# A change to a kernel

A Trainium2 kernel in raw Bass. Each change is traced through the code before it is run; then its result is given, and at the end why.

## The inputs

From the reference program:

~~~python
kernel_name = 'mk_adaln_ffn_d2_seqx_r4_790d44'
~~~

The reference program's inputs, by name, type and shape:

~~~text
x: float32 [4, 512, 512]
fside_BxSxS_0: float32 [4, 512, 512]
cond_512: float32 [4, 128]
L0_cond_w: float32 [512]
L0_cond_u: float32 [512]
L0_ffn_router_scale: float32 [512]
L0_ffn_gate_w: float32 [512, 8]
L0_ffn_gate_up: float32 [8, 512, 1024]
L0_ffn_down: float32 [8, 512, 512]
L0_ffn_per_expert_scale: float32 [8]
L1_cond_w: float32 [512]
L1_cond_u: float32 [512]
L1_ffn_Wg: float32 [512, 8]
L1_ffn_w1: float32 [8, 512, 2048]
L1_ffn_w2: float32 [8, 2048, 512]
~~~

## The kernel

This version passes the check below. Parts that the changes do not touch are left out, as marked.

~~~python
from contextlib import ExitStack
import numpy as np
import concourse.bass as bass
from concourse import mybir
F32 = mybir.dt.float32
F32R = mybir.dt.float32r
BF16 = mybir.dt.bfloat16
I32 = mybir.dt.int32
U32 = mybir.dt.uint32
ALU = mybir.AluOpType
ACT = mybir.ActivationFunctionType
AX = mybir.AxisListType
P = 128
B, T, D = 4, 512, 512
S = B * T
NT = S // P
KD = D // P
TB = T // P
E = 8
NQ = B * KD
F0 = 512
F1 = 2048
CAP = 640
NG = 40
NTAB = NG + 4
# ... lines 26 to 32 left out
NTX = CAP // P
# ... lines 34 to 38 left out
XRD = 2
# ... lines 40 to 43 left out
ROUTE = ((0, 0, NT), (1, 0, NT // 2), (1, NT // 2, NT))
def static_wait(eng, sem, value):
    if isinstance(value, int) and value <= 0:
        return
    eng.wait_ge(sem, value)
def adaln_moe_kernel(nc, x, fs_t, params, rowpar, gu, dn, wc, out):
    ctx = ExitStack()
    with ctx:
        def sb(name, shape, dt):
            return ctx.enter_context(nc.sbuf_tensor(name, shape, dt))
        def sem(name):
            return ctx.enter_context(nc.semaphore(name))
# ... lines 56 to 58 left out
        ratio_d = nc.dram_tensor("ratio_d", (NQ, P, TB, P), F32, kind="Internal").ap()
# ... lines 60 to 64 left out
        iota_t = sb("iota_t", [P, NTAB], F32)
# ... lines 66 to 74 left out
        prel = sb("prel", [P, 2, NT], F32)
        wpart = sb("wpart", [P, 3, 2, NT], BF16)
# ... lines 77 to 101 left out
        top = sb("top", [P, NT, E], F32)
# ... lines 103 to 111 left out
        ends = sb("ends", [P, E], F32)
        base = sb("base", [P, E], F32)
        eidf = sb("eidf", [P, NTAB], F32)
        eidi = sb("eidi", [P, NTAB], I32)
        chgi = sb("chgi", [P, NTAB], I32)
        vali = sb("vali", [P, NTAB], I32)
        moref = sb("moref", [P, 3, E + 1], F32)
        more = sb("more", [P, 3, E + 1], I32)
        slotf = sb("slotf", [P, 2, NT], F32)
        kept = sb("kept", [P, 2, NT], F32)
        wtok = sb("wtok", [P, 2, NT], F32)
# ... lines 123 to 127 left out
        def at(kb, name, shape, dt):
            nbytes = int(np.prod(shape[1:])) * (2 if dt == BF16 else 4)
            off = int(kb * 1024)
            assert arena0 + off + nbytes <= nc.sbuf_usable_end, (name, off + nbytes, nc.sbuf_usable_end - arena0)
            return nc.alloc_sbuf_tensor_at(name, shape, dt, offset=arena0 + off)
# ... lines 133 to 137 left out
        a_at = 72
        cA = {}
        for n, deep in (("kT", 2), ("e1", 2), ("e20", 2), ("e21", 2), ("ek", 2), ("ekv", 2), ("nb", 2), ("db", 2),
# ... lines 141 to 147 stand in the diff
        def place_of(w, n):
            return w[:, bass.ds(n, 1), :, :].rearrange("p o k f -> p (o k) f")
        wplace = cmp_m[:, :, :].rearrange("p e j -> p (e j)")[:, 0:NTAB].bitcast(I32)
# ... lines 151 to 157 left out
        rgu = [at(124 + 16 * i, f"rgu{i}", [P, KD, 2 * F0], F32) for i in range(2)]
        rdn = [at(156 + 8 * i, f"rdn{i}", [P, KD, D], F32) for i in range(2)]
        cD = {n: at(172 + 2 * i, "D_" + n, [P, T], F32)
# ... lines 161 to 167 stand in the diff
                    at(kb + 11, f"idxv{l}", [P, 2, NT, 2, NG], BF16), at(kb + 16, f"wtsv{l}", [P, 2, NT, 3, NG], BF16))
        ohlo, ohhi, idxv, wtsv = zip(tables(0, 0), tables(32, 1))
        XTh = at(64, "XTh", [P, 2, KD, CAP], F32R)
        XTl = at(84, "XTl", [P, 2, KD, CAP], F32R)
        hth = [at(112 + 3 * i, f"hth{i}", [P, W4 + WB], F32R) for i in range(2)]
        htl = [at(118 + 3 * i, f"htl{i}", [P, W4 + WB], F32R) for i in range(2)]
# ... lines 174 to 181 stand in the diff
            return w[p][:, KD * HC:].rearrange("p (s d) -> p s d", s=2)
        bank = [ctx.enter_context(nc.psum_tensor(f"bank{i}", [P, 512], F32)) for i in range(8)]
        dec = bank[7][:, 0:2 * B * KD].rearrange("p (l b c) -> p l b c", l=2, b=B)
        TR = [bank[0], bank[1]]
        HTB = [bank[2], bank[3]]
# ... lines 187 to 191 left out
        TXS = [bank[7], bank[6]]
        def quad(bk):
            return bk[:, :].rearrange("p (k f) -> p k f", k=4)
        s_par = sem("params_in")
        s_x = sem("x_in")
        s_zero = sem("zero_made")
# ... lines 198 to 203 stand in the diff
        s_vset = sem("vector_setup_steps")
        s_aset = sem("scalar_setup_steps")
# ... lines 206 to 218 left out
        s_ht, s_hte, s_lg = sem("h_turned"), sem("h_turned_copied"), sem("logits")
# ... lines 220 to 237 left out
        c_ekv, c_nf, c_nb, c_df, c_db = (sem("D_" + n) for n in ("ekv", "nf", "nb", "df", "db"))
        c_dd, c_dv, c_s1, c_s2, c_den = (sem("D_" + n) for n in ("dd", "dv", "s1", "s2", "den"))
        c_num, c_rat, c_tr, c_rt, c_out = (sem("D_" + n) for n in ("num", "rat", "tr", "rt", "ratio_stored"))
        e_x = [sem(f"E_x1_in{i}") for i in range(8)]
        e_r = [sem(f"E_ratio_in{i}") for i in range(8)]
        e_sg, e_h = sem("E_sigmoid"), sem("E_h")
        f_xg = [sem(f"F_rows_in{i}") for i in range(NTX)]
        f_w = [sem(f"F_weights_in{i}") for i in range(2)]
        f_wh1, f_wl1 = sem("F_w1_hi"), sem("F_w1_lo")
        f_wh2, f_wl2 = sem("F_w2_hi"), sem("F_w2_lo")
# ... lines 248 to 251 left out
        end_c = [sem(f"routing_ended{l}") for l in range(2)]
        end_d = sem("layer0_ended")
        end_f = sem("layer1_ended")
        def stage_ended(eng, s, of=5):
            eng.drain().then_inc(s, 1)
            eng.wait_ge(s, of)
        block = ctx.enter_context(nc.Block())
        @block.sync
        def _(sp):
# ... lines 261 to 286 left out
            sp.wait_ge(s_zero, 1)
            for l in range(2):
# ... lines 289 to 295 stand in the diff
                sp.dma_start(hbuf[0][bass.ds(b * T, T), :].rearrange("(j p) d -> p j d", p=P),
                             h_rows[:, bass.ds(b * TB, TB), :]).then_inc(s_hs[0], 16)
            def stage_a(b):
# ... lines 299 to 311 stand in the diff
                sp.wait_ge(s_euo[p], 16 * NQ // 2)
            sp.wait_ge(s_zout, 16 * NZ)
            sp.wait_ge(s_hs[0], 16 * B)
            stage_ended(sp, end_c[0])
            def load_gu(t, p):
                e = sp.value_load(eidi[0:1, bass.ds(t, 1)], min_val=0, max_val=E - 1)
                c = sp.value_load(chgi[0:1, bass.ds(t, 1)], min_val=0, max_val=1)
                static_wait(sp, d_lgu, t - 1)
# ... lines 320 to 322 left out
            def load_dn(t, p):
                e = sp.value_load(eidi[0:1, bass.ds(t, 1)], min_val=0, max_val=E - 1)
                c = sp.value_load(chgi[0:1, bass.ds(t, 1)], min_val=0, max_val=1)
                static_wait(sp, d_ldn, t - 1)
# ... lines 327 to 332 stand in the diff
            load_dn(1, 1)
            for n, src in (("kT", fs_t), ("ek", ek_d), ("e21", eu_d)):
                sp.dma_start(cD[n][:, :], src[0]).then_inc(c_in, 16)
# ... lines 336 to 338 left out
            def stage_d(i, more_chunks):
                for p in range(2):
                    if p == 1 and more_chunks:
                        sp.wait_ge(c_num, i + 1)
                        sp.wait_ge(c_db, i + 1)
                        for n, src in (("kT", fs_t), ("ek", ek_d), ("e21", eu_d)):
                            sp.dma_start(cD[n][:, :], src[i + 1]).then_inc(c_in, 16)
# ... lines 346 to 349 left out
            with sp.Fori(NQ - 1, NG // 2 - 1) as i:
                stage_d(i, False)
            for p in range(2):
# ... lines 353 to 365 stand in the diff
                sp.wait_ge(e_h, j + 1)
# ... lines 367 to 379 stand in the diff
            for p in range(2):
                sp.wait_ge(f_w[p], 16 * NGRP)
            stage_ended(sp, end_f)
            sp.wait_ge(f_yo, 16 * NG)
        @block.gpsimd
        def _(pl):
# ... lines 386 to 394 left out
            pl.wait_ge(s_const, 7)
# ... lines 396 to 399 left out
            g.tensor_copy(iota_t[:, :], iota_i[:, 0:NTAB]).then_inc(s_const, 1)
# ... lines 401 to 414 left out
            def stage_a(b, first):
                for ct in range(KD):
                    p, q = ct % 2, b * KD + ct
                    pl.wait_ge(s_dd, q + 1)
                    static_wait(pl, s_num, q - 1)
# ... lines 420 to 423 left out
                    pl.wait_ge(s_nb, q + 1)
                    g.tensor_tensor(cA["nf"][:, ct, :], cA["nf"][:, ct, :], cA["nb"][:, p, :], ALU.add)\
                     .then_inc(s_s1, 1)
                    pl.wait_ge(s_db, q + 1)
                    g.tensor_tensor(cA["df"][:, ct, :], cA["df"][:, ct, :], cA["db"][:, p, :], ALU.add)\
                     .then_inc(s_s2, 1)
                    pl.wait_ge(s_s2, q + 1)
# ... lines 431 to 433 left out
            with pl.Fori(1, B) as b:
                stage_a(b, False)
# ... lines 436 to 441 stand in the diff
                if t >= XRD:
                    pl.wait_ge(d_tx, t - XRD + 1)
                g.indirect_dma_start(xr[n][:, :], None, hbuf[0][:, :],
                                     bass.IndirectOffsetOnAxis(idx[0][:, t:t + 1], 0),
                                     bounds_check=HROWS - 1, oob_is_err=False).then_inc(d_xr[n], 16)
            def scatter_d(t):
                pl.wait_ge(d_ye, t + 1)
                if t >= 1:
                    pl.wait_ge(d_yo, 16 * t)
                g.indirect_dma_start(out[:, :], bass.IndirectOffsetOnAxis(idx[0][:, t:t + 1], 0), yb[t % 2][:, :], None,
                                     bounds_check=HROWS - 1, oob_is_err=True, compute_op=ALU.add).then_inc(d_yo, 16)
            for t in range(XRD):
                gather_d(t)
            def lo_dn(t, p):
                c = pl.value_load(chgi[0:1, bass.ds(t, 1)], min_val=0, max_val=1)
                pl.wait_ge(d_hdn, t + 1)
                static_wait(pl, d_ldn, t)
# ... lines 459 to 489 stand in the diff
            scatter_d(NG - 2)
# ... lines 491 to 498 stand in the diff
                        pl.wait_ge(f_tx, NTX * (e - 1) + j + 1)
                    g.indirect_dma_start(xg[j][:, :], None, hbuf[1][:, :],
                                         bass.IndirectOffsetOnAxis(idx[1][:, NTX * e + j:NTX * e + j + 1], 0),
                                         bounds_check=HROWS - 1, oob_is_err=False).then_inc(f_xg[j], 16)
            def scatter_f(e, j):
                t = NTX * e + j
                static_wait(pl, f_yo, 16 * t)
# ... lines 506 to 518 stand in the diff
                if g4 == 0 and e + 1 < E:
                    gather_f(e + 1)
                added = range(4 * g4, min(4 * g4 + 4, NTX)) if e >= 1 else ()
# ... lines 522 to 538 left out
            pl.wait_ge(f_yo, 16 * NG)
            stage_ended(pl, end_f)
        @block.scalar
        def _(act):
# ... lines 543 to 548 left out
            act.wait_ge(s_aset, 3)
            s.activation(dcy[:, :, :], ew[:, :, :], ACT.Exp, scale=-1.0).then_inc(s_aset, 1)
# ... lines 551 to 557 stand in the diff
                     .then_inc(s_sq, 1)
            def exps(b, ct):
                p, q = ct % 2, b * KD + ct
                act.wait_ge(s_kin[p], 16 * (2 * b + ct // 2 + 1))
                static_wait(act, s_ekv, q - 1)
                s.activation(cA["e1"][:, p, :], cA["kT"][:, p, :], ACT.Exp).then_inc(s_e1, 1)
                static_wait(act, s_dd, q - 1)
                s.activation(cA["e20"][:, p, :], cA["kT"][:, p, :], ACT.Exp,
                             bias=u_col[0][:, ct:ct + 1]).then_inc(s_e20, 1)
                static_wait(act, s_euo[p], 16 * (2 * b + ct // 2))
                s.activation(cA["e21"][:, p, :], cA["kT"][:, p, :], ACT.Exp,
                             bias=u_col[1][:, ct:ct + 1]).then_inc(s_e21, 1)
            def first_inverse(q, n):
                act.wait_ge(s_dm, q + 1)
                s.activation(cA["r0"][:, n, :], cA["dd"][:, n, :], ACT.Ln).then_inc(s_ln, 1)
# ... lines 573 to 578 stand in the diff
                    if not isinstance(b, int) or q >= 2:
# ... lines 580 to 582 left out
                    if isinstance(b, int) and q == 3:
                        act.wait_ge(s_x, 16 * B)
# ... lines 585 to 587 left out
            stage_a(0)
# ... lines 589 to 594 stand in the diff
                route_tile(0, j, j)
            def softmax(n):
# ... lines 597 to 607 stand in the diff
                static_wait(act, d_gu, t - 1)
                static_wait(act, d_hgu, t)
                s.activation(tick[0:1, 1:2], tick[0:1, 0:1], ACT.Copy)
# ... lines 611 to 613 left out
                s.activation(tick[0:1, 2:3], tick[0:1, 0:1], ACT.Copy).then_inc(d_hgu, 1)
            def hi_dn(t, p, n_in):
                c = act.value_load(chgi[0:1, bass.ds(t, 1)], min_val=0, max_val=1)
                act.wait_ge(d_rdn[p], 16 * n_in)
                static_wait(act, d_dn, t - 1)
                static_wait(act, d_hdn, t)
# ... lines 620 to 623 left out
                s.activation(tick[0:1, 4:5], tick[0:1, 0:1], ACT.Copy).then_inc(d_hdn, 1)
            def hi_x(t, p):
                act.wait_ge(d_tx, t + 1)
                s.activation(xth[p][:, :, :], quad(TX), ACT.Copy).then_inc(d_xh, 1)
# ... lines 628 to 637 left out
            def stage_d(i, first, turn, nxt=True):
                for p in range(2):
# ... lines 640 to 649 left out
                    if p == 0 and turn:
                        act.wait_ge(c_tr, i - 1)
                        s.activation(rtb[:, :, :], quad(TRD), ACT.Copy).then_inc(c_rt, 1)
                        act.wait_ge(c_rt, i - 1)
                        act.dma_start(ratio_d[i - 2], rtb[:, :, :]).then_inc(c_out, 16)
                    hi_dn(t + 1, 1 - p, i + 1 + p)
                    if p == 1 and turn:
                        act.wait_ge(c_out, 16 * (i - 1))
# ... lines 658 to 665 left out
            for j in range(NT):
                act.wait_ge(e_x[j % 8], 16 * (j // 8 + 1))
                if j >= 2:
                    act.wait_ge(e_h, j - 1)
                s.activation(sgx[j % 2][:, :], xin[j % 8][:, :], ACT.Sigmoid).then_inc(e_sg, 1)
                if j >= 1:
                    route_tile(1, j - 1, j - 1)
# ... lines 673 to 695 stand in the diff
            for G in range(NGRP):
# ... lines 697 to 714 left out
                if g == 3:
                    act.wait_ge(f_y, 4 * G + 4)
                    static_wait(act, f_yo, 16 * NTX * e)
                    for j in range(NTX):
                        s.activation(yo[j][:, :], bank[j][:, :], ACT.Copy,
                                     scale=wts[1][:, NTX * e + j:NTX * e + j + 1]).then_inc(f_ye, 1)
            stage_ended(act, end_f)
        @block.tensor
        def _(pe):
# ... lines 724 to 728 left out
            def turn_h(l, j):
                static_wait(pe, s_hte, NT * l + j - 1)
                turn_rows(HTB[j % 2], lambda k: h_rows[:, j, k * P:(k + 1) * P]).then_inc(s_ht, 1)
            def logits(l, j):
                pe.wait_ge(s_hte, NT * l + j + 1)
# ... lines 734 to 740 stand in the diff
            pe.wait_ge(s_vset, 15)
            for q in range(NQ + 8):
                if 7 <= q < NT + 7:
                    pe.wait_ge(s_h, (q - 7) // TB * KD + KD)
                    turn_h(0, q - 7)
                if 2 <= q < NQ + 2:
                    pe.wait_ge(s_rat, q - 1)
                    static_wait(pe, s_h, q - 3)
# ... lines 749 to 751 left out
            def ranks(n):
                l, j0, j1 = ROUTE[n]
# ... lines 754 to 765 left out
            def slot_tokens(n):
                l, j0, j1 = ROUTE[n]
                for k in range(2):
                    pe.wait_ge(s_oh, 2 * n + k + 1)
                    for j in range(j0, j1):
                        last = m.matmul(IDXB[l], ohlo[l][:, k, j, :],
                                        idxv[l][:, k, j, :, :].rearrange("p n g -> p (n g)"),
                                        start=(j0 == 0 and k == 0 and j == 0), stop=(j1 == NT and k == 1 and j == NT - 1),
# ... lines 774 to 792 stand in the diff
                turn_rows(TX, lambda k: xr[n][:, k * P:(k + 1) * P]).then_inc(d_tx, 1)
# ... lines 794 to 817 left out
            def down(t, p, some, n):
                pe.wait_ge(d_al, t + 1)
                pe.wait_ge(d_ldn, t + 1)
# ... lines 821 to 826 stand in the diff
                even = row_tile(t)
# ... lines 828 to 832 left out
                if turn:
                    pe.wait_ge(c_rat, i - 1)
                    turn_rows(TRD, lambda j: cD["rat"][:, j * P:(j + 1) * P]).then_inc(c_tr, 1)
# ... lines 836 to 848 left out
            for j in range(NT + 1):
# ... lines 850 to 853 left out
                    logits(1, j - 1)
# ... lines 855 to 864 stand in the diff
                turn_rows(txb, lambda k: xg[n][:, k * P:(k + 1) * P]).then_inc(f_tx, 1)
            def hidden1(f, sub, wp, xp, four, five, not_four):
# ... lines 867 to 873 left out
                with pe.If(five):
                    static_wait(pe, f_hl, 2 * f)
                    part(1, W3, WB)
                static_wait(pe, f_hl, 2 * f - 1)
# ... lines 878 to 898 left out
            def row_counts(e):
                return [pe.value_load(more[0:1, n, bass.ds(e, 1)], min_val=0, max_val=1) for n in range(3)]
            for st in range(NTX):
# ... lines 902 to 907 stand in the diff
                for q in range(4):
# ... lines 909 to 917 left out
                    if ahead and after:
                        pe.wait_ge(f_xl, NTX * (e + 2))
# ... lines 920 to 924 left out
                    if q == 0:
                        pe.wait_ge(f_wl2, 2 * G + 1)
                    if q == 2:
                        pe.wait_ge(f_wl2, 2 * G + 2)
# ... lines 929 to 937 left out
        def _(dve):
# ... lines 939 to 955 left out
            def scan(dst, src, d, reverse):
                st = slice(None, None, -1) if reverse else slice(None)
# ... lines 958 to 978 left out
                v.tensor_tensor(cA["nf"][:, ct, :], cA["nf"][:, ct, :], cA["dv"][:, ct % 2, :], ALU.add)\
# ... lines 980 to 985 left out
                v.tensor_tensor(cA["nf"][:, ct, :], cA["nf"][:, ct, :], cA["r0"][:, ct, :], ALU.mult).then_inc(s_a, 1)
# ... lines 987 to 1021 left out
            def link(ins):
                steps[0] += 1
                ins.then_inc(s_vr, 1)
                dve.wait_ge(s_vr, steps[0])
            def over_e(a):
                return a.unsqueeze(2).to_broadcast([P, a.shape[1], E])
            def choose(n):
                l, j0, j1 = ROUTE[n]
                js, nj = slice(j0, j1), j1 - j0
# ... lines 1031 to 1057 left out
                v.tensor_tensor(msk[:, js, :], oh[:, 0, js, :], oh[:, 1, js, :], ALU.add).then_inc(s_mk, 1)
            def place(n):
                l, j0, j1 = ROUTE[n]
                js = slice(j0, j1)
                dve.wait_ge(s_rk, n + 1)
                rank = RK[:, j0 * E:j1 * E].rearrange("p (j e) -> p j e", e=E)
                if l == 0:
# ... lines 1065 to 1071 left out
                    link(v.tensor_tensor(pos[:, :, :], rank, base[:, :].unsqueeze(1).to_broadcast([P, NT, E]), ALU.add))
                    link(v.tensor_tensor(cmp_t[:, :, :], ends[:, :].unsqueeze(1).to_broadcast([P, NTAB, E]),
                                         iota_t[:, :].unsqueeze(2).to_broadcast([P, NTAB, E]), ALU.is_le))
# ... lines 1075 to 1090 stand in the diff
                    link(v.memset(moref[:, :, :], 0.0))
                    for n in range(2):
                        last = v.tensor_scalar(moref[:, n, 0:E], TOT[:, 0:E], float(LIM[n]), None, ALU.is_gt)
# ... lines 1094 to 1100 stand in the diff
                link(v.tensor_reduce(slotf[:, :, js], tmp8[:, :, js, :], AX.X, ALU.add))
                if l == 1:
                    link(v.tensor_scalar(kept[:, :, js], slotf[:, :, js], float(CAP), None, ALU.is_lt))
# ... lines 1104 to 1110 left out
            def one_hots(n):
                l, j0, j1 = ROUTE[n]
                js, nj = slice(j0, j1), j1 - j0
# ... lines 1114 to 1123 left out
                for k in range(2):
# ... lines 1125 to 1129 left out
                    v.tensor_tensor(ohlo[l][:, k, js, :], lof[:, k, js].unsqueeze(2).to_broadcast([P, nj, P]),
                                    iota_c[:, :].unsqueeze(1).to_broadcast([P, nj, P]), ALU.is_equal)\
                     .then_inc(s_oh, 1)
            def tokens_of_slots(l):
# ... lines 1134 to 1140 stand in the diff
                    link(v.reciprocal(wsum[:, :], wsum[:, :]))
                    pes = rowp[:, B * P:B * P + E].unsqueeze(1).to_broadcast([P, NT, E])
                    for k in range(2):
                        last = v.tensor_tensor(tmp8[:, k, :, :], oh[:, k, :, :], pes, ALU.mult)
                    link(last)
                    link(v.tensor_reduce(pesk[:, :, :], tmp8[:, :, :, :], AX.X, ALU.add))
                    for k in range(2):
                        last = v.tensor_tensor(wtok[:, k, :], top[:, :, k], wsum[:, :], ALU.mult)
                    link(last)
# ... lines 1150 to 1176 stand in the diff
                if half == 0:
                    dve.wait_ge(d_hgu, t + 1)
                static_wait(dve, d_lgu, t)
# ... lines 1180 to 1190 left out
            def terms(q):
                dve.wait_ge(c_in, 48 * (q + 1))
                v.tensor_tensor(cD["df"][:, :], cD["ek"][:, :], cD["kT"][:, :], ALU.mult).then_inc(c_ekv, 1)
                static_wait(dve, c_dm, q)
                v.scalar_tensor_tensor(cD["dd"][:, :], cD["e21"][:, :], E30, cD["ek"][:, :],
                                       ALU.min, ALU.subtract).then_inc(c_dd, 1)
# ... lines 1197 to 1202 left out
            def scans_den(q):
                d = dec[:, 1, :, :].rearrange("p b c -> p (b c)")[:, bass.ds(q, 1)]
                dve.wait_ge(c_nb, q + 1)
                scan(cD["df"], cD["ek"], d, False).then_inc(c_df, 1)
                scan(cD["db"], cD["ek"], d, True).then_inc(c_db, 1)
            def num(q):
                dve.wait_ge(c_s1, q + 1)
                static_wait(dve, c_rat, q)
                v.tensor_tensor(cD["num"][:, :], cD["nf"][:, :], cD["e21"][:, :], ALU.add).then_inc(c_num, 1)
            def bound(q):
                dve.wait_ge(c_den, q + 1)
                v.tensor_scalar(cD["inv"][:, :], cD["dd"][:, :], 1e-8, None, ALU.max).then_inc(c_dm, 1)
            def inverse(q):
                dve.wait_ge(c_dm, q + 1)
                v.reciprocal(cD["inv"][:, :], cD["inv"][:, :]).then_inc(c_inv, 1)
            def ratio1(q):
                dve.wait_ge(c_inv, q + 1)
                static_wait(dve, c_tr, q)
                v.scalar_tensor_tensor(cD["rat"][:, :], cD["num"][:, :], -1.0, cD["inv"][:, :],
                                       ALU.mult, ALU.mult).then_inc(c_rat, 1)
# ... lines 1223 to 1228 stand in the diff
                    t = 2 * i + p
                    if p == 0 or nxt:
                        lo_x(t + 1, 1 - p)
                    dve.wait_ge(d_gelu, t + 1)
                    v.tensor_tensor(ga[:, :], ga[:, :], UP[:, :], ALU.mult).then_inc(d_act, 1)
# ... lines 1234 to 1258 left out
            def h1(j):
                dve.wait_ge(e_sg, j + 1)
                dve.wait_ge(e_r[j % 8], 16 * (j // 8 + 1))
                v.scalar_tensor_tensor(h_rows[:, j, :], sgx[j % 2][:, :], gsc[:, j // TB:j // TB + 1],
                                       rin[j % 8][:, :], ALU.mult, ALU.mult).then_inc(e_h, 1)
            for j in range(NT):
                h1(j)
# ... lines 1266 to 1279 stand in the diff
                                ALU.subtract).then_inc(f_xl, 1)
            def lo_h(f, p):
                for h, (c, n) in enumerate(PART):
# ... lines 1283 to 1293 stand in the diff
                for q in range(4):
                    f = 4 * G + q
# ... lines 1296 to 1302 left out
                if g == 3 and e + 1 < E:
                    for j in range(NTX):
                        dve.wait_ge(f_ye, NTX * e + j + 1)
# ... lines 1306 to 1339 left out
~~~

## The check

Each version is built for the chip and then run in the instruction-level simulator with its race detector on. The run must end, and the outputs must be finite and agree with the reference within bounds. A version can fail by a data race, a semaphore race, a deadlock, NaN or inf, wrong values, a read of memory that it has not written, or a refusal by the build. The simulator fills memory that was never written with NaN and refuses most reads of bytes that still belong to an earlier tile.

## Change 1, to the kernel above

~~~diff
--- before.py
+++ after.py
@@ -141,7 +141,7 @@
                         ("dv", 2), ("rat", 2), ("nf", 4), ("df", 4), ("dd", 4), ("r0", 4)):
             cA[n] = at(a_at, "A_" + n, [P, deep, T], F32)
             a_at += 2 * deep
-        hT = at(a_at, "hT", [P, 2, KD, P], F32)
+        hT = [at(a_at, "hT0", [P, 2, KD, P], F32), at(104, "hT1", [P, 2, KD, P], F32)]
         sqj = at(a_at + 4, "sqj", [P, D], F32)
         wgu = at(0, "wgu", [P, 4, KD, 2 * F0], F32R)
         wdn = at(64, "wdn", [P, 4, KD, D], F32R)
@@ -161,7 +161,7 @@
               for i, n in enumerate(("kT", "ek", "e21", "nf", "nb", "df", "db", "dd", "num", "inv", "rat"))}
         rtb = at(110, "rtb", [P, TB, P], F32)
         xin = [at(64 + 2 * i, f"xin{i}", [P, D], F32) for i in range(8)]
-        rin = [at(80 + 2 * i, f"rin{i}", [P, D], F32) for i in range(8)]
+        rin = [at(172 + 2 * i, f"rin{i}", [P, D], F32) for i in range(8)]
         sgx = [at(100 + 2 * i, f"sgx{i}", [P, D], F32) for i in range(2)]
         def tables(kb, l):
             return (at(kb, f"ohlo{l}", [P, 2, NT, P], BF16), at(kb + 8, f"ohhi{l}", [P, 2, NT, NG], BF16),
@@ -174,8 +174,8 @@
         xg = [at(2 * i, f"xg{i}", [P, D], F32) for i in range(NTX)]
         yo = [at(128 + 2 * i, f"yo{i}", [P, D], F32) for i in range(5)]
         wrw = [at(144 + 8 * i, f"wrw{i}", [P, 2048], F32) for i in range(2)]
-        wch = [at(160 + 8 * i, f"wch{i}", [P, 2048], F32R) for i in range(2)]
-        wcl = [at(176 + 8 * i, f"wcl{i}", [P, 2048], F32R) for i in range(2)]
+        wch = [at(kb, f"wch{i}", [P, 2048], F32R) for i, kb in enumerate((160, 12))]
+        wcl = [at(kb, f"wcl{i}", [P, 2048], F32R) for i, kb in enumerate((56, 176))]
         def w1c(w, p):
             return w[p][:, 0:KD * HC].rearrange("p (k f) -> p k f", k=KD)
         def w2c(w, p):
@@ -198,6 +198,7 @@
         s_zout = sem("zero_filled")
         s_xo = sem("x_to_out")
         s_hs = [sem(f"h_stored{i}") for i in range(2)]
+        s_tab, s_more = sem("tile_tables"), sem("row_counts")
         s_oh, s_idxp, s_idx = sem("slot_one_hots"), sem("slot_tokens_summed"), sem("slot_tokens")
         s_wv, s_wtp, s_wt = sem("weight_terms"), sem("slot_weights_summed"), sem("slot_weights")
         s_const = sem("pool_constants")
@@ -289,7 +290,7 @@
                 sp.dma_start(hbuf[l][S:HROWS, :], zero[:, :]).then_inc(s_zout, 16)
             sp.dma_start(out[S:HROWS, :], zero[:, :]).then_inc(s_zout, 16)
             def copy_x(b):
-                sp.dma_start(out[b * T:(b + 1) * T, :], x[b * TB:(b + 1) * TB].rearrange("j p d -> (j p) d"))\
+                sp.dma_start(out[bass.ds(b * T, T), :], x[bass.ds(b * TB, TB)].rearrange("j p d -> (j p) d"))\
                   .then_inc(s_xo, 16)
             def store_h(b):
                 sp.wait_ge(s_h, (b + 1) * KD)
@@ -299,13 +300,13 @@
                 for ct in range(KD):
                     load_k(b, ct)
                     store_e(b if ct >= 2 else b - 1, (ct + 2) % KD)
+                copy_x(b - 1)
                 store_h(b - 1)
             with sp.Fori(1, B) as b:
                 stage_a(b)
             store_e(B - 1, 2)
             store_e(B - 1, 3)
-            for b in range(B):
-                copy_x(b)
+            copy_x(B - 1)
             store_h(B - 1)
             for p in range(2):
                 sp.wait_ge(s_eko[p], 16 * NQ // 2)
@@ -327,6 +328,7 @@
                 sp.dma_start(rdn[p][:, :, :].rearrange("p k f -> p (k f)"),
                              dn[bass.ds(e, 1)].rearrange("o p f -> (o p) f"), cond=c,
                              bounds_check="skip_entire_dma").then_inc(d_rdn[p], 16)
+            sp.wait_ge(s_tab, 5)
             load_gu(0, 0)
             load_dn(0, 0)
             load_gu(1, 1)
@@ -353,13 +355,19 @@
                 sp.wait_ge(d_rgu[p], 16 * (NG // 2 + 1))
                 sp.wait_ge(d_rdn[p], 16 * (NG // 2 + 1 - p))
             sp.wait_ge(s_xo, 16 * B)
+            def load_ratio(j):
+                b0 = j // TB * KD
+                sp.dma_start(rin[j % 8][:, :].rearrange("p (c f) -> p c f", c=KD),
+                             ratio_d[b0:b0 + KD, :, j % TB, :].rearrange("c p f -> p c f")).then_inc(e_r[j % 8], 16)
+            sp.wait_ge(c_out, 16 * NQ)
+            for j in range(8):
+                load_ratio(j)
             stage_ended(sp, end_d)
             def load_x1(j):
-                n = j % 8
-                sp.dma_start(xin[n][:, :], out[j * P:(j + 1) * P, :]).then_inc(e_x[n], 16)
-                b0 = j // TB * KD
-                sp.dma_start(rin[n][:, :].rearrange("p (c f) -> p c f", c=KD),
-                             ratio_d[b0:b0 + KD, :, j % TB, :].rearrange("c p f -> p c f")).then_inc(e_r[n], 16)
+                sp.dma_start(xin[j % 8][:, :], out[j * P:(j + 1) * P, :]).then_inc(e_x[j % 8], 16)
+            def load_w(c, src, p):
+                static_wait(sp, f_wl2, c - 1)
+                sp.dma_start(wrw[p][:, :], wc[src]).then_inc(f_w[p], 16)
             for j in range(8):
                 load_x1(j)
             for j in range(NT):
@@ -367,13 +375,13 @@
                 sp.dma_start(hbuf[1][j * P:(j + 1) * P, :], h_rows[:, j, :]).then_inc(s_hs[1], 16)
                 if j + 8 < NT:
                     load_x1(j + 8)
+                    load_ratio(j + 8)
+                if j == NT - 8:
+                    load_w(0, 0, 0)
+                if j == NT - 6:
+                    load_w(1, 1, 1)
             sp.wait_ge(s_hs[1], 16 * NT)
             stage_ended(sp, end_c[1])
-            def load_w(c, src, p):
-                static_wait(sp, f_wl2, c - 1)
-                sp.dma_start(wrw[p][:, :], wc[src]).then_inc(f_w[p], 16)
-            load_w(0, 0, 0)
-            load_w(1, 1, 1)
             with sp.Fori(0, NGRP - 1) as G:
                 for p in range(2):
                     load_w(2 * G + 2 + p, 2 * G + 2 + p, p)
@@ -436,6 +444,7 @@
             inverse_check(NQ - 2, 2)
             inverse_check(NQ - 1, 3)
             stage_ended(pl, end_c[0])
+            pl.wait_ge(s_tab, 5)
             pl.wait_ge(s_idx, 1)
             def gather_d(t):
                 n = t % XRD
@@ -459,31 +468,32 @@
                 carry_wait(7)
                 with pl.If(c):
                     n = pl.value_load(wplace[0:1, bass.ds(t, 1)], min_val=0, max_val=2)
-                    g.tensor_tensor(place_of(wdn, n + 1), rdn[p][:, :, :], place_of(wdn, n).bitcast(F32), ALU.subtract)
+                    for k in range(KD):
+                        g.tensor_tensor(place_of(wdn, n + 1)[:, k, :], rdn[p][:, k, :],
+                                        place_of(wdn, n)[:, k, :].bitcast(F32), ALU.subtract)
                 g.tensor_copy(tick[0:1, 8:9], tick[0:1, 0:1]).then_inc(d_ldn, 1)
             lo_dn(0, 0)
-            gather_d(XRD)
             def stage_d(i, cond):
+                if i >= 1:
+                    scatter_d(2 * i - 2)
+                if 2 * i + 2 < NG:
+                    gather_d(2 * i + 2)
+                lo_dn(2 * i + 1, 1)
                 if cond:
                     pl.wait_ge(c_dd, i + 1)
                     g.tensor_tensor(cD["e21"][:, :], cD["dd"][:, :], cD["kT"][:, :], ALU.mult).then_inc(c_dv, 1)
-                    pl.wait_ge(c_nb, i + 1)
-                    g.tensor_tensor(cD["nf"][:, :], cD["nf"][:, :], cD["nb"][:, :], ALU.add).then_inc(c_s1, 1)
-                lo_dn(2 * i + 1, 1)
                 if i >= 1:
-                    scatter_d(2 * i - 2)
+                    scatter_d(2 * i - 1)
                 if 2 * i + 3 < NG:
                     gather_d(2 * i + 3)
                 if cond:
+                    pl.wait_ge(c_nb, i + 1)
+                    g.tensor_tensor(cD["nf"][:, :], cD["nf"][:, :], cD["nb"][:, :], ALU.add).then_inc(c_s1, 1)
                     pl.wait_ge(c_db, i + 1)
                     g.tensor_tensor(cD["df"][:, :], cD["df"][:, :], cD["db"][:, :], ALU.add).then_inc(c_s2, 1)
                     pl.wait_ge(c_s2, i + 1)
                     g.tensor_tensor(cD["dd"][:, :], cD["df"][:, :], cD["dd"][:, :], ALU.add).then_inc(c_den, 1)
                 lo_dn(2 * i + 2, 0)
-                if i >= 1:
-                    scatter_d(2 * i - 1)
-                if 2 * i + 4 < NG:
-                    gather_d(2 * i + 4)
             pl.wait_ge(s_xo, 16 * B)
             for i in range(NG // 2):
                 stage_d(i, i < NQ)
@@ -491,8 +501,6 @@
             scatter_d(NG - 1)
             pl.wait_ge(d_yo, 16 * NG)
             stage_ended(pl, end_d)
-            stage_ended(pl, end_c[1])
-            pl.wait_ge(s_idx, 2)
             def gather_f(e):
                 for j in range(NTX):
                     if e >= 1:
@@ -506,13 +514,15 @@
                 pl.wait_ge(f_ye, t + 1)
                 g.indirect_dma_start(out[:, :], bass.IndirectOffsetOnAxis(idx[1][:, t:t + 1], 0), yo[j][:, :], None,
                                      bounds_check=HROWS - 1, oob_is_err=True, compute_op=ALU.add).then_inc(f_yo, 16)
-            gather_f(0)
             def lo_w(half_of, wh_sem, wl_sem, c, p):
                 pl.wait_ge(wh_sem, c + 1)
                 g.tensor_tensor(half_of(wcl, p), half_of(wrw, p), half_of(wch, p).bitcast(F32), ALU.subtract)\
                  .then_inc(wl_sem, 1)
             lo_w(w1c, f_wh1, f_wl1, 0, 0)
+            stage_ended(pl, end_c[1])
             lo_w(w2c, f_wh2, f_wl2, 0, 0)
+            pl.wait_ge(s_idx, 2)
+            gather_f(0)
             lo_w(w1c, f_wh1, f_wl1, 1, 1)
             for G in range(NGRP):
                 e, g4 = divmod(G, NGRP // E)
@@ -551,7 +561,7 @@
             def route_tile(l, j, n):
                 p = n % 2
                 act.wait_ge(s_ht, NT * l + j + 1)
-                s.activation(hT[:, p, :, :], quad(HTB[p]), ACT.Copy).then_inc(s_hte, 1)
+                s.activation(hT[l][:, p, :, :], quad(HTB[p]), ACT.Copy).then_inc(s_hte, 1)
                 if l == 0:
                     static_wait(act, s_sq, j)
                     s.activation(sqj[:, :], h_rows[:, j, :], ACT.Square, accum_out=ssq[:, bass.ds(j, 1)])\
@@ -573,6 +583,7 @@
                 act.wait_ge(s_ln, q + 1)
                 s.activation(cA["r0"][:, n, :], cA["r0"][:, n, :], ACT.Exp, scale=-1.0).then_inc(s_r0, 1)
             def stage_a(b):
+                s.preload_act_table_set("natural_log_exp_and_others")
                 for ct in range(KD):
                     q = b * KD + ct
                     exps(b, ct)
@@ -589,6 +600,7 @@
             stage_a(1)
             with act.Fori(2, B) as b:
                 stage_a(b)
+            s.preload_act_table_set("natural_log_exp_and_others")
             first_inverse(NQ - 2, 2)
             first_inverse(NQ - 1, 3)
             for j in range(NQ - 7, NT):
@@ -597,11 +609,11 @@
                 l, j0, j1 = ROUTE[n]
                 act.wait_ge(s_lx, n + 1)
                 s.activation(ex[:, j0:j1, :], lgs[:, j0:j1, :], ACT.Exp).then_inc(s_ex, 1)
-                if j1 == NT:
-                    stage_ended(act, end_c[l])
+            stage_ended(act, end_c[0])
             act.wait_ge(s_ms, 1)
             s.activation(rms[:, :], rstd[:, :], ACT.Sqrt).then_inc(s_rms, 1)
             softmax(0)
+            act.wait_ge(s_tab, 5)
             def hi_gu(t, p, n_in):
                 c = act.value_load(chgi[0:1, bass.ds(t, 1)], min_val=0, max_val=1)
                 act.wait_ge(d_rgu[p], 16 * n_in)
@@ -673,23 +685,24 @@
                 if j == ROUTE_A:
                     softmax(1)
             route_tile(1, NT - 1, NT - 1)
+            def hi_w(half_of, wh_sem, c, p, n_in):
+                act.wait_ge(f_w[p], 16 * n_in)
+                s.activation(half_of(wch, p), half_of(wrw, p), ACT.Copy).then_inc(wh_sem, 1)
+            hi_w(w1c, f_wh1, 0, 0, 1)
+            stage_ended(act, end_c[1])
             softmax(2)
+            hi_w(w2c, f_wh2, 0, 0, 1)
             def hi_xg(st, par_next, cols, txb):
                 act.wait_ge(f_tx, st + 1)
                 s.activation(XTh[:, par_next, :, cols], quad(txb), ACT.Copy).then_inc(f_xh, 1)
-            def hi_w(half_of, wh_sem, c, p, n_in):
-                act.wait_ge(f_w[p], 16 * n_in)
-                s.activation(half_of(wch, p), half_of(wrw, p), ACT.Copy).then_inc(wh_sem, 1)
             def hi_h(f, p):
                 act.wait_ge(f_h, f + 1)
                 for h, (c, n) in enumerate(PART):
                     if h == 1:
                         static_wait(act, f_hl, 2 * f)
                     s.activation(hth[p][:, c:c + n], HB[h][:, 0:n], ACT.Relu).then_inc(f_hh, 1)
-            hi_w(w1c, f_wh1, 0, 0, 1)
             for st in range(NTX):
                 hi_xg(st, 0, slice(st * P, (st + 1) * P), TXS[st % 2])
-            hi_w(w2c, f_wh2, 0, 0, 1)
             hi_w(w1c, f_wh1, 1, 1, 1)
             act.wait_ge(s_wt, 2)
             hi_h(0, 0)
@@ -734,7 +747,7 @@
                 w = gate0s if l == 0 else gate[1]
                 LG = LGS[0 if l == 0 else 1 if j < NT // 2 else 2]
                 for k in range(KD):
-                    last = m.matmul(LG[:, j * E:(j + 1) * E], hT[:, j % 2, k, :], w[:, k, :],
+                    last = m.matmul(LG[:, j * E:(j + 1) * E], hT[l][:, j % 2, k, :], w[:, k, :],
                                     start=(k == 0), stop=(k == KD - 1))
                 last.then_inc(s_lg, 1)
             pe.wait_ge(s_const, 17)
@@ -774,19 +787,20 @@
                                         skip_group_check=True)
                 if j1 == NT:
                     last.then_inc(s_idxp, 1)
-            def slot_weights(l):
+            def slot_weights(n):
+                l, j0, j1 = ROUTE[n]
                 for k in range(2):
-                    pe.wait_ge(s_wv, 2 * l + k + 1)
-                    for j in range(NT):
+                    pe.wait_ge(s_wv, 2 * n + k + 1)
+                    for j in range(j0, j1):
                         last = m.matmul(WTSB[l], ohlo[l][:, k, j, :],
                                         wtsv[l][:, k, j, :, :].rearrange("p n g -> p (n g)"),
-                                        start=(k == 0 and j == 0), stop=(k == 1 and j == NT - 1),
+                                        start=(j0 == 0 and k == 0 and j == 0), stop=(j1 == NT and k == 1 and j == NT - 1),
                                         skip_group_check=True)
-                last.then_inc(s_wtp, 1)
+                if j1 == NT:
+                    last.then_inc(s_wtp, 1)
+            stage_ended(pe, end_c[0])
             ranks(0)
             slot_tokens(0)
-            stage_ended(pe, end_c[0])
-            slot_weights(0)
             def turn_x(t, n, n_in):
                 pe.wait_ge(d_xr[n], 16 * n_in)
                 static_wait(pe, d_xl, t)
@@ -821,6 +835,8 @@
                 static_wait(pe, d_ye, t)
                 if_rows(some, products(p, ath, atl, place_of(wdn, n), place_of(wdn, n + 1), (YD,), D), 1, d_dn)
             turn_x(0, 0, 1)
+            slot_weights(0)
+            pe.wait_ge(s_tab, 5)
             def stage_d(i, first, turn, nxt=True):
                 t = 2 * i
                 turn_x(t + 1, 1, i + 1)
@@ -855,10 +871,11 @@
                 if j == ROUTE_B - 2:
                     ranks(1)
             slot_tokens(1)
+            slot_weights(1)
+            stage_ended(pe, end_c[1])
             ranks(2)
             slot_tokens(2)
-            stage_ended(pe, end_c[1])
-            slot_weights(1)
+            slot_weights(2)
             def turn_xg(st, n, n_in, txb, before):
                 pe.wait_ge(f_xg[n], 16 * n_in)
                 static_wait(pe, f_xl, before)
@@ -902,6 +919,7 @@
                 turn_xg(st, st, 1, TXS[st % 2], st - 1)
             pe.wait_ge(f_xl, NTX)
             pe.wait_ge(f_wl1, 1)
+            pe.wait_ge(s_more, 1)
             hidden1(0, 0, 0, 0, *row_counts(0))
             def stage_f(e, g, last, now, after):
                 G, ep = 4 * e + g, e % 2
@@ -1075,16 +1093,17 @@
                     link(v.tensor_reduce(eidf[:, :], cmp_t[:, :, :], AX.X, ALU.add))
                     sign = cmp_t[:, :, 0:3]
                     link(v.tensor_scalar(eidf[:, :], eidf[:, :], float(E - 1), None, ALU.min))
-                    v.tensor_copy(eidi[:, :], eidf[:, :])
+                    v.tensor_copy(eidi[:, :], eidf[:, :]).then_inc(s_tab, 1)
                     link(v.memset(chgi[:, :], 1))
-                    v.tensor_tensor(chgi[:, 1:NG], eidf[:, 1:NG], eidf[:, 0:NG - 1], ALU.not_equal)
+                    v.tensor_tensor(chgi[:, 1:NG], eidf[:, 1:NG], eidf[:, 0:NG - 1], ALU.not_equal).then_inc(s_tab, 1)
                     link(v.memset(sign[:, :, :], 0.0))
                     link(v.tensor_tensor(sign[:, 1:NG, 0], eidf[:, 1:NG], eidf[:, 0:NG - 1], ALU.not_equal))
                     link(v.tensor_scalar(sign[:, :, 0], sign[:, :, 0], -2.0, 1.0, ALU.mult, ALU.add))
                     link(v.tensor_tensor_scan(sign[:, :, 2], sign[:, :, 0], sign[:, :, 1], 1.0, ALU.mult, ALU.add))
-                    v.tensor_scalar(wplace, sign[:, :, 2], 1.0, None, ALU.add)
-                    v.tensor_tensor(vali[:, :], iota_t[:, :], ends[:, E - 1:E].to_broadcast([P, NTAB]), ALU.is_lt)
-                    link(v.memset(chgi[:, NG:NTAB], 0))
+                    v.tensor_scalar(wplace, sign[:, :, 2], 1.0, None, ALU.add).then_inc(s_tab, 1)
+                    v.tensor_tensor(vali[:, :], iota_t[:, :], ends[:, E - 1:E].to_broadcast([P, NTAB]), ALU.is_lt)\
+                     .then_inc(s_tab, 1)
+                    v.memset(chgi[:, NG:NTAB], 0).then_inc(s_tab, 1)
                 else:
                     link(v.tensor_copy(pos[:, js, :], rank))
                 if l == 1 and j1 == NT:
@@ -1094,7 +1113,7 @@
                     link(last)
                     link(v.tensor_tensor(moref[:, 0, :], moref[:, 0, :], moref[:, 1, :], ALU.subtract))
                     link(v.tensor_scalar(moref[:, 2, :], moref[:, 0, :], -1.0, 1.0, ALU.mult, ALU.add))
-                    link(v.tensor_copy(more[:, :, :], moref[:, :, :]))
+                    v.tensor_copy(more[:, :, :], moref[:, :, :]).then_inc(s_more, 1)
                 for k in range(2):
                     last = v.tensor_tensor(tmp8[:, k, js, :], oh[:, k, js, :], pos[:, js, :], ALU.mult)
                 link(last)
@@ -1134,7 +1153,9 @@
                 dve.wait_ge(s_idxp, l + 1)
                 link(v.tensor_scalar(wts[l][:, :], IDXB[l][:, 0:NG], float(P), padrow[:, 0:1], ALU.mult, ALU.add))
                 v.tensor_tensor(idx[l][:, :], wts[l][:, :], IDXB[l][:, NG:2 * NG], ALU.add).then_inc(s_idx, 1)
-            def weights_of_slots(l):
+            def weight_parts(n):
+                l, j0, j1 = ROUTE[n]
+                js = slice(j0, j1)
                 if l == 0:
                     link(v.tensor_tensor(wsum[:, :], top[:, :, 0], top[:, :, 1], ALU.add))
                     link(v.tensor_scalar(wsum[:, :], wsum[:, :], 1e-12, None, ALU.max))
@@ -1150,27 +1171,32 @@
                     link(v.tensor_tensor(wtok[:, :, :], wtok[:, :, :], pesk[:, :, :], ALU.mult))
                 else:
                     for k in range(2):
-                        last = v.tensor_tensor(wtok[:, k, :], top[:, :, k], kept[:, k, :], ALU.mult)
+                        last = v.tensor_copy(wtok[:, k, js], top[:, js, k])
                     link(last)
-                link(v.tensor_copy(wpart[:, 0, :, :], wtok[:, :, :]))
-                link(v.tensor_tensor(prel[:, :, :], wtok[:, :, :], wpart[:, 0, :, :], ALU.subtract))
-                link(v.tensor_copy(wpart[:, 1, :, :], prel[:, :, :]))
-                link(v.tensor_tensor(wpart[:, 2, :, :], prel[:, :, :], wpart[:, 1, :, :], ALU.subtract))
+                link(v.tensor_copy(wpart[:, 0, :, js], wtok[:, :, js]))
+                link(v.tensor_tensor(wtok[:, :, js], wtok[:, :, js], wpart[:, 0, :, js], ALU.subtract))
+                link(v.tensor_copy(wpart[:, 1, :, js], wtok[:, :, js]))
+                link(v.tensor_tensor(wpart[:, 2, :, js], wtok[:, :, js], wpart[:, 1, :, js], ALU.subtract))
+            def weight_terms(n):
+                l, j0, j1 = ROUTE[n]
+                js, nj = slice(j0, j1), j1 - j0
                 for k in range(2):
-                    for n in range(3):
-                        last = v.tensor_tensor(wtsv[l][:, k, :, n, :], ohhi[l][:, k, :, :],
-                                               wpart[:, n, k, :].unsqueeze(2).to_broadcast([P, NT, NG]), ALU.mult)
+                    for i in range(3):
+                        last = v.tensor_tensor(wtsv[l][:, k, js, i, :], ohhi[l][:, k, js, :],
+                                               wpart[:, i, k, js].unsqueeze(2).to_broadcast([P, nj, NG]), ALU.mult)
                     last.then_inc(s_wv, 1)
+            def weights_of_slots(l):
                 dve.wait_ge(s_wtp, l + 1)
                 link(v.tensor_copy(wts[l][:, :], WTSB[l][:, 0:NG]))
                 link(v.tensor_tensor(wts[l][:, :], wts[l][:, :], WTSB[l][:, NG:2 * NG], ALU.add))
                 v.tensor_tensor(wts[l][:, :], wts[l][:, :], WTSB[l][:, 2 * NG:3 * NG], ALU.add).then_inc(s_wt, 1)
+            stage_ended(dve, end_c[0])
             choose(0)
+            weight_parts(0)
             place(0)
             one_hots(0)
             tokens_of_slots(0)
-            stage_ended(dve, end_c[0])
-            weights_of_slots(0)
+            weight_terms(0)
             def lo_gu(t, p, half):
                 c = dve.value_load(chgi[0:1, bass.ds(t, 1)], min_val=0, max_val=1)
                 ks = slice(half * KD // 2, (half + 1) * KD // 2)
@@ -1223,6 +1249,7 @@
             lo_gu(0, 0, 0)
             lo_gu(0, 0, 1)
             lo_x(0, 0)
+            weights_of_slots(0)
             lo_gu(1, 1, 0)
             def stage_d(i, cond, fin, nxt=True):
                 for p in range(2):
@@ -1266,14 +1293,17 @@
                 if j == ROUTE_A:
                     choose(1)
                 if j == ROUTE_B:
+                    weight_parts(1)
                     place(1)
                     one_hots(1)
+                    weight_terms(1)
+            stage_ended(dve, end_c[1])
             choose(2)
+            weight_parts(2)
             place(2)
             one_hots(2)
             tokens_of_slots(1)
-            stage_ended(dve, end_c[1])
-            weights_of_slots(1)
+            weight_terms(2)
             def lo_xg(st, par_next, cols, txb):
                 dve.wait_ge(f_xh, st + 1)
                 v.tensor_tensor(XTl[:, par_next, :, cols], quad(txb), XTh[:, par_next, :, cols].bitcast(F32),
@@ -1283,11 +1313,12 @@
                     dve.wait_ge(f_hh, 2 * f + h + 1)
                     v.scalar_tensor_tensor(htl[p][:, c:c + n], HB[h][:, 0:n], 0.0, hth[p][:, c:c + n].bitcast(F32),
                                            ALU.max, ALU.subtract).then_inc(f_hl, 1)
+            for st in range(NTX):
+                lo_xg(st, 0, slice(st * P, (st + 1) * P), TXS[st % 2])
+            weights_of_slots(1)
             dve.wait_ge(s_wt, 2)
             for j in range(5):
                 v.memset(bank[j][:, :], 0.0).then_inc(f_yz, 1)
-            for st in range(NTX):
-                lo_xg(st, 0, slice(st * P, (st + 1) * P), TXS[st % 2])
             lo_h(0, 0)
             for G in range(NGRP):
                 e, g = divmod(G, 4)
~~~

### Trace

1. Inventory, in diff order.
 - `hT` becomes a list: hT0 at `a_at`, hT1 at 104 KB.
 - `rin` moves to 172+2i; `wch` to 160/12 and `wcl` to 56/176.
 - Semaphores `s_tab` and `s_more` are new.
 - SP: `copy_x` moves into the Fori; `s_tab` wait; `load_ratio` before `end_d`; `load_w` inside the E loop.
 - Pool: `s_tab` wait, per-k `lo_dn`, new scatter/gather order, `end_c[1]` after the first `lo_w`, later `gather_f(0)`.
 - ACT: `hT[l]`, table preload, `end_c` moved before the last softmax of each layer, `hi_w` earlier.
 - PE: `slot_weights(n)` by part, `end_c` moved earlier, `s_tab` and `s_more` waits.
 - DVE: counted table writes; `weight_parts`/`weight_terms` split out; `weights_of_slots` later.

2. hT. Eight two-deep cA entries take 32 KB from 72 to 104, then dv, rat (4 each) and nf, df, dd, r0 (8 each) reach 144. hT0 is 144..148 and sqj 148..150. hT1 is [2,4,128] fp32 = 4096 B, so 104..108. It is used only for l=1, in stage E; sgx ends at 104, rtb starts at 110, XTl ends at 104, hth starts at 112. Both writer (`hT[l][:, p, :, :]`) and reader (`hT[l][:, j % 2, k, :]`) are renamed.

3. rin at 172..188 covers cD kT through dd, and it is now loaded before `end_d`. Can cD still be in use? SP first does `sp.wait_ge(c_out, 16 * NQ)` = 256. The last store follows c_rt, c_tr and c_rat of chunk 15; `ratio1` waits on c_inv, behind which stand the waits on c_dm in `inverse` and c_den in `bound`, and follows `num`, which waits c_s1. Those waits cover the Pool reads of nf, nb, df, db, dd and kT, and the DVE reads of ek and e21. All 16 ratio chunks have landed too. `load_ratio(j + 8)` still follows `e_h >= j+1`. Closed by the 256.

4. Weights during stage E. wrw is 144..160, loaded at j=8 and j=10, after `end_d`; the old hT at 144 is why hT1 moved. ACT's first half goes to wch0 (160..168), Pool's to wcl0 (56..64). Layer-1 tables: ohlo 32..40, ohhi 40..42.5, idxv 43..48, wtsv 48..55.5. xin starts at 64, rin at 172. No overlap. wch1 (12..20) and wcl1 (176..184, over rin) are written after `end_c[1]`, and DVE joins that only after all sixteen `h1`. xg is 0..10.

5. Could `end_c[1]` hang? Pool waits f_wh1 >= 1 before joining; ACT increments it in `hi_w(w1c, ...)` before its own join; that needs f_w[0] >= 16, issued by SP at j=8. PE joins after `slot_weights(1)`, needing s_wv 3 and 4; DVE gives these in `weight_terms(1)` before it joins. `softmax(2)`, `choose(2)` and `ranks(2)` are all after it. No cycle.

6. Could `end_c[0]` hang? DVE joins before `choose(0)`, ACT before the `s_ms` wait, PE before `ranks(0)`; none of the moved joins needs a routing result. SP needs stores fed by stage A, and the zero fills.

7. The layer-0 tables occupy 0..23.5 KB, over wgu, and are now built and read with stage D open. What does D write there? The scan starts at 1.0 and sign[0]=1, so wplace = 2 for the first expert: places 2 and 3, 32..64 KB. Place 0 is written only on an expert change. For t >= 2 `hi_gu` waits d_gu >= t-1, a PE increment after `slot_weights(0)`. A change at t=1 has no such printed wait, but needs an expert with at most 128 slots, against an average of 512. Improbable with these inputs.

8. s_tab: eidi, chgi body, wplace, vali and chgi tail give exactly 5. The tail `memset(chgi[:, NG:NTAB], 0)` follows a linked whole memset and is disjoint from 1:NG. SP, Pool, ACT and PE wait for 5. DVE does its own value_load without that wait; however `link(last)` on later tmp8 work makes DVE wait for later instructions on its FIFO datapath before `lo_gu`. `s_more` reaches 1 after the conversion to `more`, and PE waits before `row_counts(0)`.

9. weight_parts. For l=0 it precedes place and uses wsum, top, oh, tmp8; each step is linked, so reuse of tmp8 by place is ordered. The residual now overwrites wtok in place elementwise, with links. For l=1 `top[:, js, k]` replaces `top * kept`. Does that give dropped tokens weight? The same ohhi/ohlo one-hots form idx, where a dropped token would already corrupt an index sum unless masked. The kept-related lines after `kept` are left out; the index sums argue for masking.

10. s_wv: parts 0, 1, 2 give 2 each, waited at 2n+k+1 up to 6. In `slot_weights` only part 1 starts layer 1 and part 2 accumulates. A start clears bits across its bank, as the Trainium skill's PSUM page says. Would WTSB[1]'s start in part 1 clear IDXB[1]'s bits before `slot_tokens(2)`, or `ranks(2)` clear WTSB's? That depends on bank assignments in lines 187-191, left out. Layer 1 needs two HTB banks, two LGS, RK, TOT, IDXB and WTSB, which fit eight. Not provable either way.

11. Later reads of WTSB. Before the change, `turn_xg(0)` and `turn_x(0)` were not ordered behind that read, so WTSB[1] avoids TXS[0] and WTSB[0] avoids TX. Now hidden1(0), after f_xl, can overlap weights_of_slots(1), and tile 0's products can overlap weights_of_slots(0). A shared bank would collide, but the banks are unprinted. `dve.wait_ge(s_wt, 2)` still precedes the memset of banks 0-4.

12. Pool's stage D. i=0: gather 2 needs d_tx 1, then lo_dn(1), gather 3 needs d_tx 2. i=1: scatter 0, gather 4 (d_tx 3), lo_dn(3), scatter 1, gather 5, lo_dn(4). The last trip, i=19, scatters 36 and 37; 38 and 39 follow. Each tile is gathered and scattered once, in order. scatter(2i-1) now precedes c_s1; a hang would require ye(2i-1) to depend on work behind num(i) on DVE. That order is in left-out lines; no printed line makes the cycle. dv still precedes s1.

13. The rest. `copy_x` in the Fori covers b=0..2, then 3 after it: s_xo 64. `lo_dn` per k covers the same elements. The preload names a set holding exp and ln, according to the Trainium skill's ScalarE page.

14. Weighing: no certain fault on the printed lines. The riskiest new access is `load_ratio` into cD before `end_d`, closed by `sp.wait_ge(c_out, 16 * NQ)`. What remains is PSUM bank sharing around WTSB and the Pool/DVE order, both unprinted. Forecast: it should pass, with a bank race the main alternative.

Verdict before the run: it passes the check (chance of passing: 69 in 100).

### Result

The version passed the check. It also gave the right result on a Trainium2 chip.

## Why change 1 passed

A near version deadlocked:

~~~text
DeadlockException: Deadlock detected!
simulate(): machine quiescent with 8 timeline(s) still parked — deadlock:
  Core 0: PL waits for ACT, ACT waits for DVE, DVE waits for PL.
  The program has branches, so an instruction said to be still to come may never run.
  Core 0: PL is stuck at I-4840 (TensorTensor, kernel.py:519): F_w2_hi (Sem226) is 0 and must be >= 1. ACT I-6755 (Activation, kernel.py:690) would add 1, but comes 1 instruction after I-6753, where ACT is stuck; 63 more instructions would add to it.
[cut]
~~~

From that version to this one:

~~~diff
--- before.py
+++ after.py
@@ -520,6 +520,6 @@
                  .then_inc(wl_sem, 1)
             lo_w(w1c, f_wh1, f_wl1, 0, 0)
+            stage_ended(pl, end_c[1])
             lo_w(w2c, f_wh2, f_wl2, 0, 0)
-            stage_ended(pl, end_c[1])
             pl.wait_ge(s_idx, 2)
             gather_f(0)
@@ -690,7 +690,7 @@
                 s.activation(half_of(wch, p), half_of(wrw, p), ACT.Copy).then_inc(wh_sem, 1)
             hi_w(w1c, f_wh1, 0, 0, 1)
+            stage_ended(act, end_c[1])
             softmax(2)
             hi_w(w2c, f_wh2, 0, 0, 1)
-            stage_ended(act, end_c[1])
             def hi_xg(st, par_next, cols, txb):
                 act.wait_ge(f_tx, st + 1)
~~~

The easiest place to break is the `end_c[1]` barrier, which five engines must all join before any passes. DVE calls `stage_ended(dve, end_c[1])` before `choose(2)`, so every join must come before work that needs `choose(2)`.

In the near version ACT joined after `softmax(2)`, which waits `act.wait_ge(s_lx, n + 1)`, and Pool joined after the second `lo_w`, which needs `f_wh2`. The message closes the ring. Pool is stuck with F_w2_hi at 0. The Activation that would raise it comes 1 instruction after the one where ACT is stuck; likely that is the `s_lx` wait in `softmax(2)`. ACT waits for DVE, and DVE, likely at the barrier, waits for Pool.

Here `stage_ended(act, end_c[1])` stands before `softmax(2)`, and `stage_ended(pl, end_c[1])` after only the first `lo_w`. That one needs `f_wh1`, which ACT raises in `hi_w(w1c, f_wh1, 0, 0, 1)` before its own join; its input is loaded by SP at `j == NT - 8`. PE joins after `slot_weights(1)`, whose terms DVE makes in `weight_terms(1)` before joining. The rule comes from the code and the message: no engine may wait, before its join, on work that another does after its own.

The trace in hindsight. The forecast was right. Step 5 decided it: it followed Pool's `f_wh1`, ACT's `hi_w` and PE's `s_wv` to increments made before each join, and placed `softmax(2)` and `choose(2)` after. That is the ring the near version closed. Step 14 named `load_ratio` as riskiest instead; its 16 * NQ = 256 holds.

Step 2 is true: its "eight two-deep cA entries" and "dv, rat (4 each) and nf, df, dd, r0 (8 each) reach 144" both rest on printed lines, and 72 + 32 + 8 + 32 = 144. 

Steps 9 to 12 rested on left-out lines. The pass settles, for the simulator, their doubts on dropped tokens, WTSB banks and Pool against DVE; the chip run gave right results. Nothing printed shows that step 7's early expert change occurred in these runs.

To carry over. When a change moves work across an all-engine barrier, list for each engine every wait before its join and check that the matching increment is made before the incrementing engine's own join.
